# A change to a kernel

A Trainium2 kernel in raw Bass. Each change is traced through the code before it is run; then its result is given, and at the end why.

## The inputs

From the reference program:

~~~python
kernel_name = 'mk_conv_preact_d2_conv_nchw16_0fffe8'
_drawn_inputs = setup_inputs
def setup_inputs(seed: int = 0):
    np.random.seed(seed)
    _w = jnp.asarray
    def _rec_inputs():
        import jax
        import jax.numpy as jnp
        _gk = jax.random.key(seed)
        x = -0.000125 + 0.9999 * jax.random.normal(jax.random.fold_in(_gk, 1), (32, 16, 256, 256), jnp.float32)
        return x
    x = _rec_inputs()
    def _L0_conv_setup():
        import jax, jax.numpy as jnp
        from jax import lax
        import numpy as np
        ACTBIT = 8
        B, CIN, COUT, H, W, K = (32, 16, 16, 256, 256, 3)
        key = jax.random.key(seed)
        k1, k2, k3, k4 = jax.random.split(key, 4)
        x = jax.random.normal(k1, (B, CIN, H, W), dtype=jnp.float32)
        weight_int8 = jnp.round(jnp.clip(jax.random.normal(k2, (COUT, CIN, K, K)) * 40.0, -127.0, 127.0)).astype(jnp.float32)
        delta = jax.random.randint(k3, (COUT,), -8, -4).astype(jnp.float32)
        scale_weight = jnp.exp2(delta).astype(jnp.float32)
        bias = jax.random.normal(k4, (COUT,), dtype=jnp.float32)
        return {'x': x, 'weight_int8': weight_int8, 'scale_weight': scale_weight, 'bias': bias}
    _L0_conv_all = _L0_conv_setup()
    _L0_conv_in = {k: v for k, v in _L0_conv_all.items() if k in ('weight_int8', 'scale_weight', 'bias', )}
    del _L0_conv_all
    def _L1_conv_setup():
        import jax, jax.numpy as jnp
        import numpy as np
        from jax import lax
        K = 3
        P = 1
        _CONV_PAD = K - 1 - P
        def _rconv(a, w):
            return lax.conv_general_dilated(a, w, window_strides=(1, 1), padding=[(_CONV_PAD, _CONV_PAD), (_CONV_PAD, _CONV_PAD)], dimension_numbers=('NCHW', 'OIHW', 'NCHW'))
        key = jax.random.key(seed)
        k1, k2, k3, k4, k5 = jax.random.split(key, 5)
        N, C_IN, C_OUT, H, W = (8, 16, 16, 512, 512)
        x = jax.random.normal(k1, (N, C_IN, H, W), dtype=jnp.float32)
        scale = 1.0 / np.sqrt(C_IN * K * K)
        w_real = jax.random.normal(k2, (C_IN, C_OUT, K, K), dtype=jnp.float32) * scale
        w_imag = jax.random.normal(k3, (C_IN, C_OUT, K, K), dtype=jnp.float32) * scale
        b_real = jax.random.normal(k4, (C_OUT,), dtype=jnp.float32) * scale
        b_imag = jax.random.normal(k5, (C_OUT,), dtype=jnp.float32) * scale
        return {'x': x, 'w_real': w_real, 'w_imag': w_imag, 'b_real': b_real, 'b_imag': b_imag}
    _L1_conv_all = _L1_conv_setup()
    _L1_conv_in = {k: v for k, v in _L1_conv_all.items() if k in ('w_real', 'w_imag', 'b_real', 'b_imag', )}
    del _L1_conv_all
    return {
        "x": x,
        "L0_conv_weight_int8": _L0_conv_in["weight_int8"],
        "L0_conv_scale_weight": _L0_conv_in["scale_weight"],
        "L0_conv_bias": _L0_conv_in["bias"],
        "L1_conv_w_real": _L1_conv_in["w_real"],
        "L1_conv_w_imag": _L1_conv_in["w_imag"],
        "L1_conv_b_real": _L1_conv_in["b_real"],
        "L1_conv_b_imag": _L1_conv_in["b_imag"],
    }
def setup_inputs(seed=0):
    import zlib
    import numpy as np
    out = dict(_drawn_inputs(seed))
    spreads = {}
    factors = {}
    for name, (base, spread) in spreads.items():
        noise = np.random.default_rng([zlib.crc32(name.encode()), seed]).standard_normal(out[name].shape)
        drawn = base * np.exp(spread * noise) if base else spread * noise
        out[name] = jnp.asarray(drawn.astype(out[name].dtype))
    for name, factor in factors.items():
        out[name] = (out[name] * factor).astype(out[name].dtype)
    return out
~~~

## The kernel

This version passes the check below. Parts that the changes do not touch are left out, as marked.

~~~python
from contextlib import ExitStack
import numpy as np
import concourse.bass as bass
from concourse import mybir
B, C, N = 32, 16, 256
R = 8
HB = N // R
QU = 4
QB = HB // QU
PAIRS = HB // 2
QP = PAIRS // QU
P = R * C
EPS = 1e-5
WSCALE = 64.0
MAGIC = 1.5 * 2.0 ** 23
LEVELS = 128.0
CLIP = 127.0
TAPS = 9
NV = 3
MASKS = 6 + R + 6 + 4
STACK = 4
G = R // 2
MIXES = {(0, 0): (0, 0, 1), (1, 0): (0, 1, 1), (2, 0): (1, 2, 1),
         (0, 1): (1, 0, 1), (1, 1): (1, 1, 1), (2, 1): (0, 2, -1)}
LINE_TERMS = [(1, 0, 0, 0, -1), (2, 1, 0, 1, -1), (2, 0, 1, 0, -1), (1, 1, 1, 1, 1)]
BOUNDARY_LINKS = 16
# ... lines 27 to 86 left out
    def __init__(self, engine, sem):
        self.engine, self.sem, self.base, self.n = engine, sem, 0, 0
    def start(self, base):
        self.base, self.n = base, 0
    def link(self, instruction):
        instruction.then_inc(self.sem, 1)
        self.n += 1
        self.engine.wait_ge(self.sem, self.base + self.n)
def build(nc, x, weight_int8, scale_weight, bias0, w_real, w_imag, b_real, b_imag, out, samples=B):
    fp32, bf16, f16 = mybir.dt.float32, mybir.dt.bfloat16, mybir.dt.float16
    ALU, ACT, AX = mybir.AluOpType, mybir.ActivationFunctionType, mybir.AxisListType
# ... lines 98 to 100 left out
    with ctx:
        def sb(name, shape, dt=fp32):
            return ctx.enter_context(nc.sbuf_tensor(name, shape, dt))
        def pb(name, shape):
            return ctx.enter_context(nc.psum_tensor(name, shape, fp32))
        def sem(name):
            return ctx.enter_context(nc.semaphore(name))
# ... lines 108 to 133 left out
        bn = sb("bn", [P, PAIRS, 6])
        row_q = sb("row_q", [96, QU, N])
        sums = sb("sums", [P, 2, 2, HB])
        sums_s = sb("sums_s", [P, 3, 2, 3, HB])
        images = sb("images", [P, QU, N])
        iuv_hi = sb("iuv_hi", [P, 2, 2, P], f16)
        iuv_lo = sb("iuv_lo", [P, 2, 2, P], f16)
# ... lines 141 to 151 left out
        def floats(t):
            names = " ".join("abcd"[:len(t.shape) - 1])
            return t.rearrange(f"p {names} -> p ({names})").bitcast(fp32)
        nat_f, stack_f, uvh_f, uvl_f = ([floats(t[:, b]) for b in range(2)] for t in (nat, stack, uv_hi, uv_lo))
        def taps_at(t, at):
            return (t[:, at:at + 288].rearrange("p (t o a b) -> p t o a b", t=2, o=C, a=3))
        def combined_at(t, at):
            return (t[:, at:at + 288].rearrange("p (t a s o) -> p t a s o", t=2, a=3, s=3))
        def factors_at(t, at):
            return t[:, at:at + 288].rearrange("p (j m o) -> p j m o", j=3, m=6)
# ... lines 162 to 187 left out
        rows_ps = conv_ps[:, 0, :].rearrange("p (e w) -> p e w", e=2)
        load_s = [[sem(f"load{i}{q}") for q in range(QU)] for i in range(2)]
        halo_s = [sem(f"halo_s{q}") for q in range(QU)]
        store_1, table_s, weight_s = sem("store_1"), sem("table_s"), sem("weight_s")
        p1_dve, p1_act, first_s = sem("p1_dve"), sem("p1_act"), sem("first_s")
# ... lines 193 to 208 left out
        block = ctx.enter_context(nc.Block())
        conv_of = [[j] if j < 8 else [2 * j - 8, 2 * j - 7] if j < 12 else [] for j in range(PAIRS)]
        def quant_of(j):
            return (1, j + 8) if j < 8 else (2, j - 8)
        def periods(engine, period):
            period(-1, 1, False, True, True)
            with engine.Fori(0, SP2 - 1) as i:
                for u in range(2):
                    period(i, u, True, True, True)
            period(SP2 - 1, 0, True, True, False)
            period(SP2 - 1, 1, True, False, False)
        def mixes(mix, conv, t):
            return mix if t < HB else conv
        def wait_stacked(engine, s, t):
            if t < 0 or t >= HB:
                s, t = s + t // HB, t % HB
            j = t // 2
            engine.wait_ge(stack_s[j % 2][t % 2], 64 * (PAIRS // 2 * s + j // 2 + 1))
        @block.sync
        def _(sp):
# ... lines 229 to 253 left out
            sp.dma_start(bias_at[0:1, 0, 1, 0:C], b_imag[None, :]).then_inc(weight_s, 16)
            def load(k, u, q, rs=range(R)):
                src = x[k].rearrange("c (h r) w -> c r h w", r=R)
                for r in rs:
                    sp.dma_start(img[u][C * r:C * r + C, QB * q:QB * q + QB, :],
                                 src[:, r, QB * q:QB * q + QB, :]).then_inc(load_s[u][q], 16)
            def store(s, u, q, rs):
                dst = out[s].rearrange("c (h r) w -> c r h w", r=R)
                for r in rs:
                    sp.dma_start(dst[:, r, QB * q:QB * q + QB, :],
                                 img[u][C * r:C * r + C, QB * q:QB * q + QB, :]).then_inc(store_1, 16)
            with sp.Fori(0, SP2) as i:
                for u in range(2):
                    for q in range(QU):
                        sp.wait_ge(p1_dve, (2 * i + u) * QU + q + 1)
                        sp.sem_inc(tick_s, 1)
                        sp.wait_ge(p1_act, (2 * i + u) * QU + q + 1)
                        sp.sem_inc(tick_s, 1)
                        load(2 * i + u, u, q)
            for u in range(2):
                for q in range(QU):
                    sp.wait_ge(p1_dve, (samples + u) * QU + q + 1)
                    sp.sem_inc(tick_s, 1)
                    sp.wait_ge(p1_act, (samples + u) * QU + q + 1)
                    sp.sem_inc(tick_s, 1)
                    if (u, q) != (1, QU - 1):
                        load(u, u, q)
            def halo_rows(k, c):
                sp.wait_ge(quant_s, PAIRS * k + QP * (c + 1))
                sp.sem_inc(tick_s, 1)
                lo, hi = QB * c, QB * c + QB
                for dw in range(3):
                    n = min(hi, HB - 1) - lo
                    sp.dma_start(halo[32 * dw:32 * dw + C, lo + 1:lo + 1 + n, :],
                                 quant[P - C:P, lo:lo + n, dw:dw + N]).then_inc(halo_s[c], 16)
                    f = max(lo, 1)
                    sp.dma_start(halo[32 * dw + C:32 * dw + 2 * C, f - 1:hi - 1, :],
                                 quant[0:C, f:hi, dw:dw + N]).then_inc(halo_s[c], 16)
            def restack(s, t):
                n, j, b = HB * s + t, t // 2, t % 2
                sp.wait_ge(parts_2, n + 3)
                sp.sem_inc(tick_s, 1)
                sp.wait_ge(mix_1, n)
                sp.sem_inc(tick_s, 1)
                for g in range(G):
                    sp.dma_start(stack[:, b, g], nat[32 * g:32 * g + 32, b]).then_inc(stack_s[j % 2][b], 16)
            def halo_ready(k, c):
                sp.wait_ge(conv_s, PAIRS * (k - 1) + QP * min(c + 2, QU))
                sp.sem_inc(tick_s, 1)
                halo_rows(k, c)
            def period(i, u, mix, conv, ahead):
                s = 2 * i + u
                lower, upper = range(R // 2), range(R // 2, R)
                for t in range(HB):
                    if mixes(mix, conv, t + 2):
                        restack(s, t + 2)
                    j, b = t // 2, t % 2
                    if t == 0 and mix and conv:
                        halo_ready(s + 1, 1)
                    if t in (8, 16) and conv:
                        c = t // 8 + 1
                        if mix:
                            halo_ready(s + 1, c)
                        else:
                            halo_rows(s + 1, c)
                    if t == 24 and ahead:
                        halo_ready(s + 2, 0)
                    if t in (8, 9, 16, 17, 24, 25) and mix:
                        q = t // 8 - 1
                        sp.wait_ge(done_2, HB * s + QB * (q + 1) + 2)
                        sp.sem_inc(tick_s, 1)
                        store(s, u, q, upper if b else lower)
                    if t in (11, 12, 19, 20, 27, 28) and ahead and mix:
                        q = t // 8 - 1
                        sp.wait_ge(store_1, 16 * R * (QU * s + q + 1) + 1)
                        sp.sem_inc(tick_s, 1)
                        load(s + 2, u, q, lower if b else upper)
                    if t in (3, 4) and mix and conv:
                        sp.wait_ge(store_1, 16 * R * QU * s + 1)
                        sp.sem_inc(tick_s, 1)
                        load(s + 1, 1 - u, QU - 1, lower if b else upper)
                if mix:
                    sp.wait_ge(done_2, HB * s + HB + 2)
                    sp.sem_inc(tick_s, 1)
                    store(s, u, QU - 1, range(R))
            sp.sem_inc(store_1, 1)
            for c in range(2):
                halo_rows(0, c)
            periods(sp, period)
            sp.wait_ge(store_1, 16 * R * QU * samples + 1)
        @block.scalar
        def _(act):
            act.sem_inc(p1_act, 8)
            junk = [quant[:, QB * a:QB * a + QB, 1:N + 1] for a in range(4)]
            with act.Fori(0, SP2) as i:
                for u in range(2):
                    k = 2 * i + u
                    first = neg_first[:, bass.ds(k, 1)]
                    for q in range(QU):
                        act.wait_ge(load_s[u][q], 16 * R * (i + 1))
                        act.wait_ge(p1_act, QU * k + q + 7)
                        act.sem_inc(tick_s, 1)
                        if q == 0:
                            nc.scalar.activation(first, img[u][:, 0, 0:1], ACT.Copy, scale=-1.0).then_inc(first_s, 1)
                            act.wait_ge(first_s, k + 1)
                            act.sem_inc(tick_s, 1)
                        rows = img[u][:, QB * q:QB * q + QB, :]
                        nc.scalar.activation(junk[q % 2], rows, ACT.Identity, bias=first,
                                             accum_out=p1[:, 0, bass.ds(k, 1), q])
                        nc.scalar.activation(junk[2 + q % 2], rows, ACT.Square, bias=first,
                                             accum_out=p1[:, 1, bass.ds(k, 1), q]).then_inc(p1_act, 1)
            def scale_pair(i, u, j):
                k = 2 * i + u
                act.wait_ge(load_s[u][j // QP], 16 * R * (SP2 + i + 1))
                act.wait_ge(rounded_s, PAIRS * k + j)
                act.sem_inc(tick_s, 1)
                nc.scalar.activation(scaled[:], img[u][:, 2 * j:2 * j + 2, :], ACT.Identity,
                                     bias=b0[:, bass.ds(k, 1)], scale=a0[:, bass.ds(k, 1)]).then_inc(scaled_s, 1)
            def z_block(s, u, t):
                n, v, hb = HB * s + t, (u + t // HB) % 2, t % HB
                act.wait_ge(zb_s, s + 1 + t // HB)
                act.wait_ge(parts_2, n + 1)
                act.sem_inc(tick_s, 1)
                nc.scalar.activation(z[:, hb % 2], img[v][:, hb, :], ACT.Identity,
                                     bias=norm[v][:, 2:3], scale=norm[v][:, 0:1]).then_inc(z_s, 1)
            def z_high(s, t):
                n, b = HB * s + t, t % 2
                act.wait_ge(z_s, n + 1)
                if not (isinstance(n, int) and n < 2):
                    wait_stacked(act, s, t - 2)
                nc.scalar.activation(nat[:, b, 2, 0], z[:, b], ACT.Copy)
            def products_high(s, t):
                n, b = HB * s + t, t % 2
                act.wait_ge(zw_s, n + 1)
                nc.scalar.activation(nat[:, b, 0], zw[:, b], ACT.Copy).then_inc(hi_s, 1)
            def uv_high(s, t):
                n, b = HB * s + t, t % 2
                act.wait_ge(mix_1, n + 2)
                act.wait_ge(fin_1, n)
                nc.scalar.activation(uv_hi[:, b], mix_ps[t % 4][:].rearrange("p e v g x -> p (e v) (g x)"),
                                     ACT.Copy, scale=1.0 / WSCALE).then_inc(uvh_s, 1)
            def period(i, u, mix, conv, ahead):
                s = 2 * i + u
                for t in range(HB):
                    j, b = t // 2, t % 2
                    if mixes(mix, conv, t + 3):
                        z_block(s, u, t + 3)
                    if mixes(mix, conv, t + 2):
                        products_high(s, t + 2)
                    if mixes(mix, conv, t + 1):
                        uv_high(s, t + 1)
                    if b and (conv if j < 8 else ahead):
                        d, jq = quant_of(j)
                        scale_pair(i + (u + d) // 2, (u + d) % 2, jq)
                    if mixes(mix, conv, t + 3):
                        z_high(s, t + 3)
                    if conv and t in (9, 17, 21, 25):
                        c = (9, 17, 21, 25).index(t)
                        act.wait_ge(mean_s, QU * (s + 1) + c + 1)
                        act.wait_ge(iuv_s, s + 1)
                        nc.scalar.activation(row_q[:, c, :], mean_ps, ACT.Copy).then_inc(meanc_s, 1)
                    if conv and t == HB - 1:
                        act.wait_ge(iuv_s, s + 2)
                        act.wait_ge(line_mm_s, s + 2)
                        act.wait_ge(img_mm_s, s + 1)
                        nc.scalar.activation(iuv_hi[:].rearrange("p e v c -> p (e v) c")[:, :, 0:96],
                                             iuv_ps, ACT.Copy).then_inc(iuvh_s, 1)
            act.wait_ge(scale_s, 1)
            for j in range(8):
                scale_pair(0, 0, j)
            periods(act, period)
        @block.gpsimd
        def _(pool):
            pool.wait_ge(table_s, 16 * 8)
            pool.wait_ge(factors_s, 1)
            shape = [P, 4, R, C]
            t0, t1 = mix_a, mix_b
            def parts(j):
                return lin_st[:, j][:, :, None, :].to_broadcast(shape)
            def column(i):
                return mask[:, i:i + 1][:, :, None, None].to_broadcast([P, 2, G, 32])
            halves = [t0[:, 2 * i:2 * i + 2].rearrange("p m (g r) o -> p m g (r o)", g=G) for i in range(2)]
            with pool.Fori(0, HB) as hb:
                at = [mix_w[:, hb, :, m].rearrange("p g (v x) -> p v g x", v=2) for m in range(3)]
                w6 = [mix_wave[:, bass.ds(hb, 1)].rearrange("p h r j -> p (h r) j")[:, :, j][:, None, :, None]
                      .to_broadcast(shape) for j in range(3)]
                step = [0]
                def link(instruction):
                    step[0] += 1
                    instruction.then_inc(setup_p, 1)
                    pool.wait_ge(setup_p, 6 * hb + step[0])
                pool.wait_ge(weights_1, hb + 1)
                link(nc.gpsimd.tensor_tensor(t0, parts(0), w6[0], ALU.mult))
                link(nc.gpsimd.tensor_tensor(t1, parts(1), w6[1], ALU.mult))
                link(nc.gpsimd.tensor_tensor(t0, t0, t1, ALU.add))
                link(nc.gpsimd.tensor_tensor(t1, parts(2), w6[2], ALU.mult))
                link(nc.gpsimd.tensor_tensor(t0, t0, t1, ALU.add))
                nc.gpsimd.tensor_tensor(at[0], halves[0], column(4), ALU.mult)
                link(nc.gpsimd.tensor_tensor(mix_q, halves[1], column(23), ALU.mult))
                nc.gpsimd.tensor_tensor(at[1], halves[0], at[0], ALU.subtract)
                nc.gpsimd.tensor_tensor(at[2], halves[1], mix_q, ALU.subtract).then_inc(weights_1, 1)
            pool.wait_ge(gpow_s, 1)
            nc.gpsimd.tensor_tensor(p1_u[:, 0:samples], p1_v[:, 0:samples], expo.to_broadcast([P, samples]), ALU.pow).then_inc(gpow_s, 1)
            pool.wait_ge(gmax_s, 1)
            nc.gpsimd.partition_all_reduce(gmax, p1_max, P, bass.bass_isa.ReduceOp.max).then_inc(gall_s, 1)
            def products(s, t):
                n, b = HB * s + t, t % 2
                pool.wait_ge(z_s, n + 1)
                pool.wait_ge(parts_2, n + 1)
                nc.gpsimd.tensor_tensor(zw[:, b], z[:, b:b + 1, :].to_broadcast([P, 2, N]), wave_w[:],
                                        ALU.mult).then_inc(zw_s, 1)
            def line_products(m):
                pool.wait_ge(fold_s, m + 1)
                pool.wait_ge(sums_done, m)
                nc.gpsimd.tensor_tensor(
                    fold_wave[:], fold[:, None, :, :].to_broadcast([P, 2, 2, N // 2]),
                    wave_w[:, :, None, 0:N // 2].to_broadcast([P, 2, 2, N // 2]), ALU.mult).then_inc(foldw_s, 1)
            def period(i, u, mix, conv, ahead):
                s = 2 * i + u
                for t in range(HB):
                    j, b = t // 2, t % 2
                    if mixes(mix, conv, t + 3):
                        products(s, t + 3)
                    if conv and b < len(conv_of[j]):
                        line_products(PAIRS * (s + 1) + conv_of[j][b])
                    if conv and t == 25:
                        pool.wait_ge(veps_s, s + 2)
                        nc.gpsimd.tensor_tensor(norm[1 - u][:, 0:2], g_var, expo.to_broadcast([P, 2]),
                                                ALU.pow).then_inc(pow_s, 1)
            periods(pool, period)
        @block.vector
        def _(dve):
            dve.sem_inc(p1_dve, 8)
            dve.sem_inc(weights_1, 1)
            for s0, n0 in ((parts_2, 2), (uvl_3, 3), (done_2, 2)):
                dve.sem_inc(s0, n0)
            setup = Tally(dve, setup_c)
            for tile in (cst[:], nat[:, 1], nat[:, 0, 3, 1], stack[:], uv_hi[:], fold[:], quant[:, :, 0:1], quant[:, :, N + 1:N + 2],
                         halo[:, 0, :], halo[:, HB - 1, :], image_w[:], conv0_w[:], conv0_f):
                last = nc.vector.memset(tile, 0.0)
                setup.link(last)
            setup.link(nc.vector.memset(expo, -0.5))
            dve.sem_inc(pads_s, 1)
            dve.wait_ge(table_s, 16 * 8)
            dve.wait_ge(weight_s, 16 * (7 * R + 9 + 6 + 2))
            for w9, dl in ((raw, dl_w), (raws, dl_ws), (rawp, dl_wp)):
                for t in range(2):
                    taps = [w9[:, t, :, :, b].rearrange("p o a -> p a o") for b in range(3)]
                    nc.vector.tensor_copy(dl[:, t, :, 0, :], taps[1])
                    nc.vector.tensor_tensor(dl[:, t, :, 1, :], taps[0], taps[2], ALU.add)
                    setup.link(nc.vector.tensor_tensor(dl[:, t, :, 2, :], taps[0], taps[2], ALU.subtract))
            for dl, lf in ((dl_w, lin), (dl_ws, lin_sk)):
                for (v, uv), (fam, t, sign) in MIXES.items():
                    m = 2 * v + uv
                    own, other = dl[:, fam, :, t, :], dl[:, 1 - fam, :, t, :]
                    nc.vector.tensor_scalar(lf[:, 0, m], own[:, 1], float(sign), None, ALU.mult)
                    nc.vector.scalar_tensor_tensor(lf[:, 1, m], own[:, 0], float(sign), own[:, 2], ALU.mult,
                                                   ALU.add if sign > 0 else ALU.subtract)
                    d = sign if fam == 0 else -sign
                    setup.link(nc.vector.scalar_tensor_tensor(lf[:, 2, m], other[:, 0], float(d), other[:, 2],
                                                              ALU.mult, ALU.subtract if d > 0 else ALU.add))
            for j in range(3):
                first, second = lin_st[:, j, 0:2], lin_st[:, j, 2:4]
                setup.link(nc.vector.tensor_scalar(first, lin_sk[:, j, 2:4], mask[:, 20:21], None, ALU.mult))
                nc.vector.scalar_tensor_tensor(first, lin_sk[:, j, 0:2], mask[:, 21:22], first, ALU.mult, ALU.add)
                setup.link(nc.vector.tensor_scalar(second, lin_sk[:, j, 4:6], mask[:, 22:23], None, ALU.mult))
            dve.sem_inc(factors_s, 1)
            mask4 = mask[:, 0:4][:, :, None].to_broadcast([P, 4, C])
            for j in range(3):
                for i, (v, uv, _, _, sign) in enumerate(LINE_TERMS):
                    last = nc.vector.scalar_tensor_tensor(
                        line_w[:, 4 * j + i], lin[:, j, 2 * v + uv][:, None, :].to_broadcast([P, 4, C]),
                        float(sign), mask4, ALU.mult, ALU.mult)
            setup.link(last)
            for (v, uv), (fam, t, sign) in MIXES.items():
                for kind, m, part, dk, f in ((0, 0, fam, 1, 1), (0, 1, 1 - fam, 1, 1 if fam == 0 else -1),
                                             (1, 2, fam, -1, 1), (2, 2, 1 - fam, -1, -1 if fam == 0 else 1)):
# ... lines 531 to 562 left out
            with dve.Fori(0, SP2) as i:
                for u in range(2):
                    for q in range(QU):
                        dve.wait_ge(load_s[u][q], 16 * R * (i + 1))
                        rows = img[u][:, QB * q:QB * q + QB, :]
                        nc.vector.tensor_reduce(p1[:, 2, bass.ds(2 * i + u, 1), q], rows, AX.XY, ALU.max)
                        nc.vector.tensor_reduce(p1[:, 3, bass.ds(2 * i + u, 1), q], rows, AX.XY,
                                                ALU.min).then_inc(p1_dve, 1)
            dve.wait_ge(p1_dve, 8 + samples * QU)
            dve.wait_ge(p1_act, 8 + samples * QU)
            S_ = slice(0, samples)
            cnt = float(HB * N)
# ... lines 575 to 590 left out
            setup.link(nc.vector.tensor_reduce(p1_t[:, S_], p1[:, 2, S_, :], AX.X, ALU.max))
            setup.link(nc.vector.tensor_reduce(p1_m[:, S_], p1[:, 3, S_, :], AX.X, ALU.min))
            setup.link(nc.vector.tensor_tensor(p1_t[:, S_], p1_t[:, S_], p1_w[:, S_], ALU.subtract))
            setup.link(nc.vector.tensor_tensor(p1_m[:, S_], p1_w[:, S_], p1_m[:, S_], ALU.subtract))
# ... lines 595 to 605 left out
            def round_pair(k, j, first=False):
                c = j // QP
                if not first:
                    dve.wait_ge(conv_s, PAIRS * (k - 1) + QP * (c + 1))
                    dve.wait_ge(halo_s[c], 96 * k)
                dve.wait_ge(scaled_s, PAIRS * k + j + 1)
                rows = quant[:, 2 * j:2 * j + 2, 1:N + 1]
                nc.vector.tensor_scalar(rows, scaled[:], MAGIC, MAGIC, ALU.add, ALU.subtract).then_inc(rounded_s, 1)
                dve.wait_ge(rounded_s, PAIRS * k + j + 1)
                nc.vector.tensor_scalar(rows, rows, CLIP, -CLIP, ALU.min, ALU.max).then_inc(quant_s, 1)
            def split_z(s, t):
                n, b = HB * s + t, t % 2
                dve.wait_ge(hi_s, n + 1)
                nc.vector.tensor_tensor(nat[:, b, 3, 0], z[:, b], nat[:, b, 2, 0], ALU.subtract)
                nc.vector.tensor_tensor(nat[:, b, 1], zw[:, b], nat[:, b, 0], ALU.subtract)
                nc.vector.tensor_copy(nat[:, b, 2, 1], nat[:, b, 0, 1]).then_inc(parts_2, 1)
            def split_uv(s, t):
                n, b = HB * s + t, t % 2
                dve.wait_ge(uvh_s, n + 1)
                nc.vector.scalar_tensor_tensor(
                    uv_lo[:, b], mix_ps[t % 4][:].rearrange("p e v g x -> p (e v) (g x)"), 1.0 / WSCALE,
                    uv_hi[:, b], ALU.mult, ALU.subtract).then_inc(uvl_3, 1)
            def sum_lines(k, c):
                dve.wait_ge(foldw_s, PAIRS * k + c + 1)
                for cs in range(2):
                    last = nc.vector.tensor_reduce(
                        sums[:, cs, :, 2 * c:2 * c + 2].rearrange("p e b -> p b e"),
                        fold_wave[:, cs].rearrange("p b (w e) -> p b e w", e=2), AX.X, ALU.add)
                last.then_inc(sums_done, 1)
            def layer0_pair(k, u, c):
                m = PAIRS * k + c
                rows = img[u][:, 2 * c:2 * c + 2, :]
                dve.wait_ge(conv_s, m + 1)
                nc.vector.scalar_tensor_tensor(rows, conv_ps[:], out_scale, rows, ALU.mult, ALU.add).then_inc(x1_s, 1)
                dve.wait_ge(x1_s, m + 1)
                nc.vector.bn_stats(bn[:, c, :], rows).then_inc(bn_s, 1)
                if c:
                    sum_lines(k, c - 1)
                dve.wait_ge(foldw_s, m)
                nc.vector.tensor_tensor(fold[:], rows[:, :, 0:N // 2], rows[:, :, N // 2:N],
                                        ALU.subtract).then_inc(fold_s, 1)
            def finish_block(s, u, hb):
                dve.wait_ge(fin_1, HB * s + hb + 2)
                for e in range(2):
                    rows = img[u][:, hb, e:N:2]
                    last = nc.vector.scalar_tensor_tensor(rows, fin_ps[hb % 2][:, e, :],
                                                          line_b[u][:, e, hb:hb + 1], rows, ALU.add, ALU.add)
                last.then_inc(done_2, 1)
# ... lines 654 to 674 left out
            def row_means(k, u, ch):
                dve.wait_ge(meanc_s, QU * (k + 1))
                one, c_, s_ = slice(0, 32), slice(32, 64), slice(64, 96)
                def add(to, q, of, op):
                    return nc.vector.tensor_tensor(row_q[to, 0, :], row_q[to, 0, :], row_q[of, q, :], op)
# ... lines 680 to 691 left out
                ch.link(nc.vector.tensor_tensor(row_q[:, 3, :], row_q[:, 1, :], wave_w[0:96, 1, :], ALU.mult))
                ch.link(nc.vector.tensor_reduce(isum_t, row_q[:, 2:4, :].rearrange("p v (w e) -> p v e w", e=2),
                                                AX.X, ALU.add))
                for sign in range(2):
                    f = (1.0 - 2 * sign) / N
                    nc.vector.tensor_scalar(isum[:, sign, :, 0:2], isum_t, f, None, ALU.mult)
                    last = nc.vector.tensor_scalar(isum[:, sign, :, 2:3], isum_t[:, :, 0:1], f, None, ALU.mult)
                last.then_inc(zbar_s, 1)
                sum_lines(k, PAIRS - 1)
                dve.wait_ge(sums_done, PAIRS * (k + 1))
                dve.wait_ge(line_mm_s, k)
                ch.link(nc.vector.tensor_scalar(sums_s[:, 0, :, 0:2, :], sums[:], norm[u][:, 0:1], 1.0 / N,
                                                ALU.mult, ALU.mult))
                ch.link(nc.vector.tensor_copy(sums_s[:, 0, :, 2, :], sums_s[:, 0, :, 0, :]))
                for j in range(2):
                    for cs in range(2):
                        last = nc.vector.tensor_tensor(
                            sums_s[:, 1 + j, cs], sums_s[:, 0, cs],
                            wave_h[:, j:j + 1, :].to_broadcast([P, 3, HB]), ALU.mult)
                last.then_inc(linesc_s, 1)
                return ch
            def line_bias(k, u):
                dve.wait_ge(line_mm_s, k + 1)
                dve.wait_ge(iuvh_s, k + 1)
                for half in range(2):
                    rows = slice(64 * half, 64 * half + 64)
                    last = nc.vector.tensor_scalar(line_b[u][rows].rearrange("p e h -> p (e h)"), line_ps[half],
                                                   bias2[rows, 0:1], None, ALU.add)
                last.then_inc(line_b_s, 1)
                nc.vector.tensor_copy(isum_b[:], isum_ps).then_inc(line_b_s, 1)
                dve.wait_ge(line_b_s, 2 * (k + 1))
            def split_images(k):
                dve.wait_ge(iuvh_s, k + 1)
                nc.vector.tensor_tensor(iuv_lo[:].rearrange("p e v c -> p (e v) c")[:, :, 0:96], iuv_ps,
                                        iuv_hi[:].rearrange("p e v c -> p (e v) c")[:, :, 0:96],
                                        ALU.subtract).then_inc(iuvl_s, 1)
            def images_out(k, ch):
                dve.wait_ge(img_mm_s, k + 1)
                for e in range(2):
                    last = nc.vector.tensor_scalar(images[:, 0, 128 * e:128 * e + 128], rows_ps[:, e, :],
                                                   isum_b[:, e:e + 1], None, ALU.add)
                ch.link(last)
                c_, s_, one = slice(0, 32), slice(32, 64), slice(64, 96)
                for q, to, of, f in ((1, c_, s_, 1.0), (1, s_, c_, -1.0), (2, c_, c_, -1.0), (2, s_, s_, -1.0),
                                     (3, c_, s_, -1.0), (3, s_, c_, 1.0), (1, one, one, 1.0), (2, one, one, 1.0),
                                     (3, one, one, 1.0)):
                    last = nc.vector.tensor_scalar(images[to, q, :], images[of, 0, :], f, None, ALU.mult)
                last.then_inc(images_s, 1)
                assert ch.n == BOUNDARY_LINKS, ch.n
            def period(i, u, mix, conv, ahead):
                s = 2 * i + u
                ch = None
                for t in range(HB):
                    j, b = t // 2, t % 2
                    if mixes(mix, conv, t + 2):
                        split_z(s, t + 2)
                    if mixes(mix, conv, t + 1):
                        split_uv(s, t + 1)
                    if conv and b < len(conv_of[j]):
                        layer0_pair(s + 1, 1 - u, conv_of[j][b])
                    if mix:
                        finish_block(s, u, t)
                    if b and (conv if j < 8 else ahead):
                        d, jq = quant_of(j)
                        round_pair(s + d, jq, not mix and d == 1)
                    if conv and t == 25:
                        ch = statistics(s + 1, 1 - u)
                    if conv and t == 27:
                        row_means(s + 1, 1 - u, ch)
                    if conv and t == 31:
                        line_bias(s + 1, 1 - u)
                        split_images(s + 1)
                if conv:
                    images_out(s + 1, ch)
            dve.wait_ge(weights_1, HB + 1)
            setup.link(nc.vector.memset(images[:], 0.0))
            for j in range(8):
                round_pair(0, j, True)
            periods(dve, period)
        @block.tensor
        def _(pe):
            pe.sem_inc(mix_1, 1)
            pe.sem_inc(fin_1, 1)
            pe.wait_ge(table_s, 16 * 8)
            pe.wait_ge(gstat_s, 1)
            nc.tensor.matmul(misc_ps[:, 0:samples], group[:, 0, :], p1_m[:, 0:samples], start=True,
                             stop=True).then_inc(gpe_s, 1)
            pe.wait_ge(gstat_s, 2)
            nc.tensor.matmul(misc_ps[:, 32:32 + samples], group[:, 0, :], p1_m[:, 0:samples], start=True,
                             stop=True).then_inc(gpe_s, 1)
            def mix_block(s, t):
                n, hb, b = HB * s + t, t % HB, t % 2
                wait_stacked(pe, s, t)
                pe.wait_ge(uvl_3, n)
                for e in range(2):
                    for g in range(G):
                        for i, of in enumerate((0, 0, 1)):
                            last = nc.tensor.matmul(
                                mix_ps[t % 4][:, e, :, g, :], stack[:, b, g, of, e:N:2], mix_w[:, hb, g, i, :],
                                start=i == 0, stop=i == 2)
                last.then_inc(mix_1, 1)
            def turned(out_ps, e, hi, lo, pick, first, last_one):
                ident, t_hi, t_lo = turn[:, 0, :], turn[:, 1 + 2 * e, :], turn[:, 2 + 2 * e, :]
                seq = [(pick(hi, e, 0), ident), (pick(lo, e, 0), ident), (pick(hi, 1 - e, 1), t_hi),
                       (pick(hi, 1 - e, 1), t_lo), (pick(lo, 1 - e, 1), t_hi)]
                for i, (a, b) in enumerate(seq):
                    got = nc.tensor.matmul(out_ps, a, b, start=first and i == 0, stop=last_one and i == 4)
                return got
            def finish_block(s, t):
                n, b = HB * s + t, t % 2
                pe.wait_ge(uvl_3, n + 4)
                pe.wait_ge(done_2, n + 1)
                if t == 0:
                    pe.wait_ge(images_s, s + 1)
                nc.tensor.matmul(fin_ps[b][:], spread[:, t % QB, :], images[:, t // QB, :], start=True, stop=False)
                for e in range(2):
                    last = turned(fin_ps[b][:, e, :], e, uv_hi, uv_lo,
                                  lambda part, par, uv: part[:, b, 2 * par + uv, :], False, e == 1)
                last.then_inc(fin_1, 1)
            def conv_pair(k, c):
                m = PAIRS * k + c
                q = c // QP
                pe.wait_ge(quant_s, PAIRS * k + QP * (q + 1))
                pe.wait_ge(halo_s[q], 96 * (k + 1))
                pe.wait_ge(halo_s[min(q + 1, QU - 1)], 96 * (k + 1))
                pe.wait_ge(x1_s, m)
                if c == 0:
                    pe.wait_ge(images_s, k)
                for dw in range(3):
                    nc.tensor.matmul(conv_ps[:], conv0_w[:, dw, :], quant[:, 2 * c:2 * c + 2, dw:dw + N],
                                     start=dw == 0, stop=False)
                nc.tensor.matmul(conv_ps[:], conv0_w[0:96, 3, :], halo[:, 2 * c:2 * c + 2, :], start=False,
                                 stop=True).then_inc(conv_s, 1)
            def row_mean_quarter(k, u, q):
                pe.wait_ge(x1_s, PAIRS * k + QP * (q + 1))
                pe.wait_ge(meanc_s, QU * k + q)
                if q == 0:
                    pe.wait_ge(line_b_s, 2 * k)
                    pe.wait_ge(iuvl_s, k)
                for b in range(QB):
                    last = nc.tensor.matmul(mean_ps, row_mean[:, b, :], img[u][:, QB * q + b, :], start=b == 0,
                                            stop=b == QB - 1)
                last.then_inc(mean_s, 1)
            def group_stats(k):
                pe.wait_ge(meanc_s, QU * (k + 1))
                for sem_in, col, sem_out in ((meane_s, 0, gmean_s), (e_s, 1, gvar_s)):
                    pe.wait_ge(sem_in, k + 1)
                    for layout in range(2):
                        at = 2 * col + layout
                        last = nc.tensor.matmul(stat_ps[:, at:at + 1], group[:, layout, :], mean_e[:, col:col + 1],
                                                start=True, stop=True)
                    last.then_inc(sem_out, 1)
            def image_mixes(k, u):
                pe.wait_ge(zbar_s, k + 1)
                pe.wait_ge(veps_s, k + 1)
                for e in range(2):
                    for v in range(NV):
                        nc.tensor.matmul(iuv_ps[:, 2 * e:2 * e + 2, :], row_q[:, 1 + v, e:N:2],
                                         image_w[:, v, :, 0:96], start=v == 0, stop=v == NV - 1)
                for i, (v, uv, cs, other, sign) in enumerate(LINE_TERMS):
                    last = nc.tensor.matmul(isum_ps, image_w[:, v, uv, :],
                                            isum[:, 0 if sign > 0 else 1, cs, other:other + 2],
                                            start=i == 0, stop=i == 3)
                last.then_inc(iuv_s, 1)
                pe.wait_ge(linesc_s, k + 1)
                pe.sem_inc(tick_s, 1)
                for half in range(2):
                    rows = slice(64 * half, 64 * half + 64)
                    for i in range(12):
                        _, _, cs, other, _ = LINE_TERMS[i % 4]
                        last = nc.tensor.matmul(line_ps[half], line_w[rows, i].rearrange("p r o -> p (r o)"),
                                                sums_s[rows, i // 4, cs, other:other + 2, :].rearrange("p e h -> p (e h)"),
                                                start=i == 0, stop=i == 11)
                last.then_inc(line_mm_s, 1)
            def image_rows(k):
                pe.wait_ge(iuvl_s, k + 1)
                for e in range(2):
                    last = turned(rows_ps[:, e, :], e, iuv_hi, iuv_lo, lambda t, par, uv: t[:, par, uv, :], True, True)
                last.then_inc(img_mm_s, 1)
            def period(i, u, mix, conv, ahead):
                s = 2 * i + u
                for t in range(HB):
                    j, b = t // 2, t % 2
                    if conv and t in (8, 16, 20, 24):
                        row_mean_quarter(s + 1, 1 - u, (8, 16, 20, 24).index(t))
                    if mixes(mix, conv, t + 1):
                        mix_block(s, t + 1)
                    if conv and b < len(conv_of[j]):
                        conv_pair(s + 1, conv_of[j][b])
                    if mix:
                        finish_block(s, t)
                    if conv and t == 25:
                        group_stats(s + 1)
                    if conv and t == 29:
                        image_mixes(s + 1, 1 - u)
                if conv:
                    image_rows(s + 1)
            pe.wait_ge(weights_1, HB + 1)
            periods(pe, period)
_INS = ["x", "L0_conv_weight_int8", "L0_conv_scale_weight", "L0_conv_bias", "L1_conv_w_real",
        "L1_conv_w_imag", "L1_conv_b_real", "L1_conv_b_imag"]
def kernel(**inputs):
    import concourse.bacc as bacc
    from concourse.bass_utils import run_bass_kernel_spmd
    nc = bacc.Bacc("TRN2", target_bir_lowering=False, num_devices=1)
    arrays, args = {}, []
    for name in _INS:
        a = np.ascontiguousarray(inputs[name])
        arrays[f"in_{name}"] = a
        args.append(nc.dram_tensor(f"in_{name}", a.shape, mybir.dt.from_np(a.dtype), kind="ExternalInput").ap())
    args.append(nc.dram_tensor("out", (B, C, N, N), mybir.dt.float32, kind="ExternalOutput").ap())
    build(nc, *args)
    r = run_bass_kernel_spmd(nc, [arrays], core_ids=[0])
    return r.results[0]["out"]
~~~

## The check

Each version is built for the chip and then run in the instruction-level simulator with its race detector on. The run must end, and the outputs must be finite and agree with the reference within bounds. A version can fail by a data race, a semaphore race, a deadlock, NaN or inf, wrong values, a read of memory that it has not written, or a refusal by the build. The simulator fills memory that was never written with NaN and refuses most reads of bytes that still belong to an earlier tile. The race detector takes semaphore waits and drains, with what follows from them, as order. Queue order serves between TensorE's matmuls and transposes, except in the row-tile case below; on another engine it does not order a compute instruction's write after an earlier compute instruction's read, whatever the distance. It also counts as data races, when nothing orders them, two engines on one PSUM bank and 32-partition quadrant, reads included; two matmuls from different row tiles of one tiling mode into one bank and quadrant; and two Pool instructions in which different Q7 cores both read or both write the same 16 partitions, the cores being counted from each operand's start partition. A wait on an engine's compute instruction covers its earlier compute instructions. Most reads of SBUF or PSUM bytes last written under another tensor's name are refused, padding included.

## Change 1, to the kernel above

~~~diff
--- before.py
+++ after.py
@@ -305,8 +305,8 @@
                 s = 2 * i + u
                 lower, upper = range(R // 2), range(R // 2, R)
                 for t in range(HB):
-                    if mixes(mix, conv, t + 2):
-                        restack(s, t + 2)
+                    if mixes(mix, conv, t + 3):
+                        restack(s, t + 3)
                     j, b = t // 2, t % 2
                     if t == 0 and mix and conv:
                         halo_ready(s + 1, 1)
@@ -396,17 +396,16 @@
                 s = 2 * i + u
                 for t in range(HB):
                     j, b = t // 2, t % 2
-                    if mixes(mix, conv, t + 3):
-                        z_block(s, u, t + 3)
-                    if mixes(mix, conv, t + 2):
-                        products_high(s, t + 2)
                     if mixes(mix, conv, t + 1):
                         uv_high(s, t + 1)
+                    if mixes(mix, conv, t + 3):
+                        z_high(s, t + 3)
+                        products_high(s, t + 3)
                     if b and (conv if j < 8 else ahead):
                         d, jq = quant_of(j)
                         scale_pair(i + (u + d) // 2, (u + d) % 2, jq)
-                    if mixes(mix, conv, t + 3):
-                        z_high(s, t + 3)
+                    if mixes(mix, conv, t + 4):
+                        z_block(s, u, t + 4)
                     if conv and t in (9, 17, 21, 25):
                         c = (9, 17, 21, 25).index(t)
                         act.wait_ge(mean_s, QU * (s + 1) + c + 1)
@@ -472,8 +471,8 @@
                 s = 2 * i + u
                 for t in range(HB):
                     j, b = t // 2, t % 2
-                    if mixes(mix, conv, t + 3):
-                        products(s, t + 3)
+                    if mixes(mix, conv, t + 4):
+                        products(s, t + 4)
                     if conv and b < len(conv_of[j]):
                         line_products(PAIRS * (s + 1) + conv_of[j][b])
                     if conv and t == 25:
@@ -743,12 +742,12 @@
                 ch = None
                 for t in range(HB):
                     j, b = t // 2, t % 2
-                    if mixes(mix, conv, t + 2):
-                        split_z(s, t + 2)
+                    if conv and b < len(conv_of[j]):
+                        layer0_pair(s + 1, 1 - u, conv_of[j][b])
                     if mixes(mix, conv, t + 1):
                         split_uv(s, t + 1)
-                    if conv and b < len(conv_of[j]):
-                        layer0_pair(s + 1, 1 - u, conv_of[j][b])
+                    if mixes(mix, conv, t + 3):
+                        split_z(s, t + 3)
                     if mix:
                         finish_block(s, u, t)
                     if b and (conv if j < 8 else ahead):
@@ -813,7 +812,8 @@
                 q = c // QP
                 pe.wait_ge(quant_s, PAIRS * k + QP * (q + 1))
                 pe.wait_ge(halo_s[q], 96 * (k + 1))
-                pe.wait_ge(halo_s[min(q + 1, QU - 1)], 96 * (k + 1))
+                if c % QP == QP - 1 and q + 1 < QU:
+                    pe.wait_ge(halo_s[q + 1], 96 * (k + 1))
                 pe.wait_ge(x1_s, m)
                 if c == 0:
                     pe.wait_ge(images_s, k)
@@ -874,10 +874,10 @@
                     j, b = t // 2, t % 2
                     if conv and t in (8, 16, 20, 24):
                         row_mean_quarter(s + 1, 1 - u, (8, 16, 20, 24).index(t))
+                    if conv and b < len(conv_of[j]):
+                        conv_pair(s + 1, conv_of[j][b])
                     if mixes(mix, conv, t + 1):
                         mix_block(s, t + 1)
-                    if conv and b < len(conv_of[j]):
-                        conv_pair(s + 1, conv_of[j][b])
                     if mix:
                         finish_block(s, t)
                     if conv and t == 25:
~~~

### Trace

1. Hunks in order.
- SP: `restack(s, t + 2)` becomes `restack(s, t + 3)`; touches nat, stack, stack_s, and the waits on parts_2 and mix_1.
- ACT: order becomes uv_high(t+1), z_high(t+3), products_high(t+3), scale_pair, z_block(t+4); touches z, zw, nat, uv_hi, img, norm.
- Pool: products moves from t+3 to t+4; touches z, zw.
- DVE: order becomes layer0_pair, split_uv(t+1), split_z(t+3), finish_block.
- PE conv_pair: the wait on `halo_s[q+1]` applies only to the last pair of a quarter.
- PE period: conv_pair precedes mix_block.

2. Block coverage. In period(-1, 1, False, True, True), `mixes` turns true for z_block at t=28 (argument 32, n=0), and n=0..3 are issued at t=28..31. z_high, products_high, split_z and restack begin at t=29 with n=0..2. A middle period starts with z_block(4) and restack(3), so the sequences join. In the last period conv is False, so z_block stops at t=27 (block 31) and restack at t=28 (block 31). No block is skipped or repeated.

3. Does z, with two slots, survive the extra block ahead? z_block(n) waits `parts_2, n + 1`. parts_2 is seeded with 2, so split_z(n-2) has finished. That split waited hi_s ≥ n-1, given by products_high(n-2), which follows z_high(n-2) on ACT and waited on zw_s from products(n-2). All three readers of the old slot (ACT, Pool, DVE) are finished. For n=4: parts_2 ≥ 5 is reached after split_z(2). Closed.

4. zw slot: products(n) waits parts_2 ≥ n+1, so split_z(n-2) and, through hi_s, products_high(n-2) have read it. Its input is covered by `z_s, n + 1`. ACT's own read of z in z_high also waits z_s.

5. nat slot: restack(n-2) reads all of nat[:, b]. z_high(n) runs `wait_stacked(act, s, t - 2)` first, and products_high(n) now follows it directly. split_z(n) writes only after hi_s ≥ n+1, so it inherits that order. The guard skips n=0 and n=1, where no earlier restack exists. n=2 occurs in the prologue at t=31 and waits stack_s[0][0] ≥ 64, which restack(0), issued at SP t=29, supplies.

6. stack slot: restack(n) waits mix_1 ≥ n. mix_1 is seeded with 1, so mix_block(n-2) is finished. n=0 and n=1 pass on the seed; n=2 needs mix_block(0) at PE t=31. Can two DMA groups share one stack_s count? restack(n+4) uses the same semaphore as n. It comes after z_high(n+2) waited for the full 64 of n, and after mix_block(n) waited for it. The Trainium skill's "DMA: Bandwidth & Descriptors" warns that partial increments of two DMAs in flight can satisfy one wait; here the groups n and n+4 never overlap.

7. Is a cycle created inside one trip? Dependencies at trip t:
- PE conv_pair(t) needs older halo and x1_s. mix_block(t+1) needs restack(t+1), SP t-2, and split_uv(t-3). finish_block(t) needs split_uv(t), DVE t-1, and done_2 from finish(t-2).
- ACT uv_high(t+1) needs mix_block(t+1), PE t. z_high(t+3) needs restack(t+1), SP t-2. products_high(t+3) needs products(t+3), Pool t-1. z_block(t+4) needs split_z(t+2), DVE t-1.
- DVE layer0 needs conv_s from PE t and foldw_s from Pool at most t-1. split_uv and split_z need ACT t. finish needs PE t.
- SP restack(t+3) needs DVE t and mix_block(t+1), PE t. Pool products(t+4) needs ACT t.
PE feeds ACT, ACT feeds DVE and Pool, DVE feeds SP; nothing in PE's trip waits on SP, DVE or ACT of the same trip. No cycle there.

8. halo around SP's new waits. At t=0 SP does restack(3), which needs mix_block(1) at PE t=0, now after conv_pair(0). With the old wait, conv_pair(0) would need halo_s[1], issued only after that restack. The new condition removes it: c=0 waits only halo_s[0], issued at t=24 before. Pair 3 (t=6) needs chunk 1 from SP t=0; pair 7 (t=14) chunk 2 from t=8; pair 11 (t=19) chunk 3 from t=16. All are earlier trips.

9. Does any early pair read a halo row not yet written? Chunk q writes rows 8q+1..8q+8 of the first 16 partitions per dw and rows 8q-1..8q+6 of the second. Pair 4q reads 8q and 8q+1; row 8q of the first part comes from chunk q-1, which pair 4q-1 waited for. Pairs 4q+1 and 4q+2 stay within chunk q. Pair 4q+3 reads row 8q+7 of the second part, from chunk q+1: exactly where `c % QP == QP - 1` waits. Pair 15 uses row 31, whose second part is the memset zero. Reads are covered.

10. The next sample's halo writes: halo_ready(k, c) waits conv_s for QP*min(c+2, 4) pairs of sample k-1. The row 8c+8 reader is pair 4c+4, below 4c+8; for c=3 all 16 are waited for. The old DMA writes of chunk c were waited by pair 4c, so overwrite order survives the dropped wait. DVE's quant overwrite has its own `halo_s[c], 96 * k`.

11. The boundary at t=25..31. Pool t=25 does products(29) before the veps_s wait. z_block(29) at ACT t=25 needs split_z(27), DVE t=24, so pow can follow. z_block(32) at t=28 waits `zb_s, s + 1 + t // HB`. statistics is partly left out, but its call is DVE t=25 and row_means is t=27; the printed feeders are Pool t=25, ACT mean copies through t=25 and PE group_stats t=25. The wait also covers DVE's earlier layer0 writes of img. norm[1-u] is rewritten at t=25, after its last z_block reader in the previous period.

12. End of period: ACT t=31 does z_block(35), needing split_z(33) from DVE t=30, then iuv_hi. DVE's line_bias waits iuvh_s, having finished split_z(34), fed by the earlier products_high(34). SP waits done_2 for block 31 before restack(3) of the next sample, needed only at ACT t=2 and PE t=2.

13. PSUM: mix_block(n) waits uvl_3 ≥ n (seed 3), so split_uv(n-4) and, through uvh_s, uv_high(n-4) have left mix_ps[n%4]. split_uv reads after uvh_s, so ACT and DVE never share the bank. conv_ps is held by x1_s ≥ m, and after rows_ps by `images_s, k`, still inside conv_pair. The swapped order changes neither.

14. uv slots: uv_high(n) waits fin_1 ≥ n (seed 1), so PE finish(n-2) is done; that waited split_uv(n-2). In DVE's new order, layer0 touches img[1-u] and finish_block img[u], with no shared operand. Load waits still fall before scale_pair: q0 loaded at SP t=11 and 12, used at ACT t=17.

15. Forecast: no fault found. The riskiest new access is conv_pair reading halo without the next chunk, closed by the wait at `c % QP == QP - 1`; next is z_block(t+4), closed by parts_2 ≥ n+1. The remaining uncertainty is in the omitted statistics lines. The version is expected to pass.

Verdict before the run: it passes the check (chance of passing: 88 in 100).

### Result

The version passed the check.

## Why change 1 passed

A near version deadlocked:

~~~text
DeadlockException: Deadlock detected!
simulate(): machine quiescent with 8 timeline(s) still parked — deadlock:
  Core 0: PE waits for SP, SP waits for DVE, DVE waits for PE.
  The program has branches, so an instruction said to be still to come may never run.
  Core 0: PE is stuck at I-9518 (EventSemaphore, just before kernel.py:820): halo_s1 (Sem109) is 96 and must be >= 192. SP I-707 (DMACopy, kernel.py:287) would add 16, but comes 11 instructions after I-684, where SP is stuck; 17 more instructions would add to it.
[cut]
~~~

From that version to this one:

~~~diff
--- before.py
+++ after.py
@@ -813,5 +813,6 @@
                 pe.wait_ge(quant_s, PAIRS * k + QP * (q + 1))
                 pe.wait_ge(halo_s[q], 96 * (k + 1))
-                pe.wait_ge(halo_s[min(q + 1, QU - 1)], 96 * (k + 1))
+                if c % QP == QP - 1 and q + 1 < QU:
+                    pe.wait_ge(halo_s[q + 1], 96 * (k + 1))
                 pe.wait_ge(x1_s, m)
                 if c == 0:
~~~

The narrowest place is the start of a period with mix and conv. PE now runs `conv_pair` before `mix_block`, and DVE runs `layer0_pair` before `split_z`. SP runs `restack(s, 3)` before `halo_ready(s + 1, 1)`.

That restack waits `parts_2, n + 3`. At s=0 this is 6 with a seed of 2, so it needs `split_z` of block 3. DVE issues that only after `layer0_pair` has waited for `conv_s` from pair 0.

The near version made every pair wait `halo_s[min(q + 1, QU - 1)]`. At k=1, pair 0 then needed halo_s1 ≥ 96·2 = 192. Chunk 1 adds 6 DMAs × 16 = 96 per sample, and the second 96 stood behind the blocked restack. The message gives that ring (PE, SP, DVE) and "is 96 and must be >= 192". It does not name the pair; pair 0 is likely.

Here `if c % QP == QP - 1 and q + 1 < QU:` leaves pair 0 needing only `halo_s[0]`, issued at t=24 a period earlier. Pair 3 at t=6 is the first to wait for chunk 1. The shorter wait is sound: of quarter q's rows, only 8q+7 comes from chunk q+1, and pair 4q+3 reads it.

The old kernel kept the wide wait safely: SP restacked block 2 at t=0, and DVE issued `split_z` of that block before `layer0_pair`. The deciding rule, in-order issue with blocking waits, comes from the code and the message.

On a chip. No chip run of this version is shown, and a pass in the simulator leaves that open.

The trace in hindsight. The forecast was right. Step 8 decided it, with step 9: it saw that under the old wait `conv_pair(0)` depends on a halo chunk issued behind `restack(3)`. It named the `mix_block(1)` edge; the ring in the message runs through DVE, and `split_z(3)` behind `layer0_pair` is the edge that fits.

Step 7 is false in "nothing in PE's trip waits on SP, DVE or ACT of the same trip". At t=25 `group_stats` waits `meanc_s, QU * (k + 1)`, whose last increment is ACT's at t=25, and after t=31 `image_rows` waits `iuvl_s` from DVE's t=31. Both follow that trip's `mix_block` and `finish_block`, so no ring forms.

Step 11 rested partly on the left-out statistics lines; the pass settles that doubt for the simulator.

To carry over. When a DMA issue moves behind a wait that needs a later pipeline block, follow the ring through each engine's new order, and check that a narrowed consumer wait still covers exactly the rows each pair reads.
